# A change to a kernel

A Trainium2 kernel in raw Bass. Each change is traced through the code before it is run; then its result is given, and at the end why.

## The inputs

From the reference program:

~~~python
kernel_name = 'mk_sandwich_d1_jaxref_r4_f5bb2b'
~~~

The reference program's inputs, by name, type and shape:

~~~text
L0_attn_x: float32 [8, 512, 256]
L0_attn_Wqk_t: float32 [256, 256]
L0_attn_Wv_t: float32 [256, 256]
L0_attn_Wo_t: float32 [256, 256]
L0_attn_tau_t: float32 [16, 1, 1]
L0_attn_Wqk_c: float32 [256, 256]
L0_attn_Wv_c: float32 [256, 256]
L0_attn_Wo_c: float32 [256, 256]
L0_attn_tau_c: float32 [8, 1, 1]
L0_attn_ln1_w: float32 [256]
L0_attn_ln1_b: float32 [256]
L0_attn_ln2_w: float32 [256]
L0_attn_ln2_b: float32 [256]
L0_attn_gamma1: float32 [256]
L0_attn_gamma2: float32 [256]
L0_ffn_w_router: float32 [256, 8]
L0_ffn_w1: float32 [8, 256, 1024]
L0_ffn_b1: float32 [8, 1024]
L0_ffn_w2: float32 [8, 1024, 256]
L0_ffn_b2: float32 [8, 256]
~~~

## The kernel

This version passes the check below. Parts that the changes do not touch are left out, as marked.

~~~python
import collections
import math
import struct
from contextlib import ExitStack
import numpy as np
import concourse.bass as bass
from concourse import mybir
B, N, D = 8, 512, 256
H, DH = 16, 16
CH, CDH = 8, 32
NE, HID = 8, 1024
EPS = 1e-5
P = 128
C = N // P
KC = D // P
TOK = B * N
SUB = 256
HALVES = SUB // P
SUBTILES = (2 * TOK + NE * (SUB - 1)) // SUB
PAIRS = 2 * TOK // (2 * SUB)
SINGLES = SUBTILES - 2 * PAIRS
NUNITS = PAIRS + SINGLES
BEGUN = -(-(2 * N * (B - 2) - NE * (2 * SUB - 1)) // (2 * SUB))
LEFT_PAIRS = PAIRS - BEGUN
LEFT = SUBTILES - 2 * BEGUN
BLOCKS = HALVES * SUBTILES
STEPS_E = TOK // SUB
VE = 2 * NE
ROW = D + 4
W1ROW = (D + 1) * HID // P
W2ROW = HID * D // P + D
GROUPS = H // 4
SETS = 2 * GROUPS
UNITS = 4 * SETS
KA = 102
PRE_USES, POST_USES, LATE_USES = 7, 18, 4
# ... lines 37 to 43 stand in the diff
                      ("iota8", 4 * NE), ("region", 4 * NE), ("token", B * C), ("steps", NE * STEPS_E),
                      ("before", VE * VE), ("regions", VE), ("expert_steps", VE), ("unit", LEFT),
                      ("offset", LEFT), ("single", 3 * SINGLES), ("lane", 1), ("lanes", 2 * HALVES),
                      ("dump", BLOCKS)]:
    CONST[_name] = (_at, _width)
    _at += _width
NCONST = _at
VEC = {}
_at = 0
for _name, _width in [("gamma1", D), ("gamma2", D), ("tau_t", H), ("tau_c", 2), ("ln1_w", KC), ("ln1_b", KC),
                      ("ln2_w", KC), ("ln2_b", KC), ("router", KC * NE)]:
    VEC[_name] = (_at, _width)
# ... lines 56 to 62 stand in the diff
           11: ['top'], 13: ['prefix', 'begin']}
STEPS = [name for at in (EARLY_AT, PRE_AT, POST_AT, LATE_AT) for names in at.values() for name in names] + ['tables']
TAIL_AT = {0: [('chan', B - 2)], 2: [('chan_add', B - 2)], 4: [('chan_stats', B - 2)], 7: [('chan_norm', B - 2)],
           9: [('z3t0', B - 2), ('residual', B - 1)], 10: [('z3t1', B - 2)], 11: [('logits', B - 2)], 12: [('soft', B - 2)],
           13: [('top', B - 2)], 16: [('prefix', B - 2)],
           17: [('untok0', B - 1)], 18: [('untok1', B - 1)], 20: [('ontok', B - 1)], 22: [('proj', B - 1)], 25: [('z2', B - 1)],
           26: [('x2t', B - 1)], 28: [('qkc', B - 1)], 30: [('gram', B - 1)], 32: [('dist', B - 1)], 33: [('soft_c', B - 1)],
           36: [('mix', B - 1)], 38: [('weff', B - 1)], 40: [('chan', B - 1)], 42: [('chan_add', B - 1)], 43: [('chan_stats', B - 1)],
           45: [('chan_norm', B - 1)], 47: [('z3t0', B - 1)], 48: [('z3t1', B - 1)], 49: [('logits', B - 1)], 50: [('soft', B - 1)],
           51: [('top', B - 1)], 55: [('prefix', B - 1)], 58: [('tables', B - 1)]}
def schedule(eng, own):
    do = dict.fromkeys(STEPS + ["att", "att_end", "unit0", "drain0", "unit1", "drain1"], lambda *_: None)
    do.update(own)
    def body(b, par, att=True, early=False, pre=False, post=False, late=False, first=False):
        for pos in range(2 * SETS):
            if att:
                do["att"](b, par, pos, first)
            for flag, at, of, of_par in ((post, POST_AT, b - 1, 1 - par), (late, LATE_AT, b - 2, par), (early, EARLY_AT, b + 2, par),
                                         (pre, PRE_AT, b + 1, 1 - par)):
                for name in at.get(pos, []):
                    if flag:
                        do[name](of, of_par)
            if att:
                do["att_end"](b, par, pos, first)
    body(-2, 0, att=False, early=True)
    body(-1, 1, att=False, early=True, pre=True)
    body(0, 0, early=True, pre=True, first=True)
    body(1, 1, early=True, pre=True, post=True)
    with eng.Fori(0, B // 2 - 2) as lap:
# ... lines 92 to 98 left out
def tail(own):
    do = dict.fromkeys(STEPS, lambda *_: None)
# ... lines 101 to 105 left out
def at_least(eng, sem, value):
    if not isinstance(value, int) or value > 0:
        eng.wait_ge(sem, value)
def wait_alone(eng, sem, value, spare):
    eng.wait_ge(sem, value)
    eng.sem_inc(spare, 1)
class Chain:
    def __init__(self, eng, sem, per):
        self.eng, self.sem, self.per, self.n, self.b = eng, sem, per, 0, 0
# ... lines 115 to 120 left out
    def wait(self, spare=None):
        self.eng.wait_ge(self.sem, self.b * self.per + self.n)
        if spare is not None:
            self.eng.sem_inc(spare, 1)
def program(nc, x, weights, vecs, consts, experts1, experts2, out):
# ... lines 126 to 129 left out
    qs = nc.dram_tensor("q_parts", (KC, 3, DH, H // KC, N), bf16, kind="Internal").ap()
    ns = nc.dram_tensor("norm_parts", (3, H, N), bf16, kind="Internal").ap()
# ... lines 132 to 134 left out
    with outer:
# ... lines 136 to 139 left out
        sb, _, sem = make(outer)
        alone = sem("alone")
# ... lines 142 to 152 left out
        def stats(v, chain, src, st, mv, var, signal):
            v.sem_inc(alone, 1)
            for c in range(C):
                chain.did(v.bn_stats(st[:, c, :], src(c)))
            chain.wait(alone)
# ... lines 158 to 162 left out
        sb, pb, sem = make(outer)
# ... lines 164 to 166 left out
        OT = sb("OT", [P, GROUPS, N], f32)
# ... lines 168 to 205 left out
        sb, pb, _ = make(mix)
# ... lines 207 to 211 left out
        QP = sb("QP", [P, KC, 3, N], bf16)
        SQ = sb("SQ", [P, KC, N], f32)
        NF = sb("NF", [H, 2, N], f32)
        NP = sb("NP", [H, 3, N], bf16)
        ZERO = sb("ZERO", [P, C * ROW], f32)
        OPA = sb("OPA", [KA, 2, 8 * N], bf16)
        OPB = sb("OPB", [KA, 2, 8 * N], bf16)
        VA = sb("VA", [P, 2, C, H, 32], f32)
        E = sb("E", [P, 2, 4, 2, N], f32)
        PS = pb("PS", [P, 2, 2, N], f32)
        PO = pb("PO", [P, N], f32)
        PA = pb("PA", [P, N], f32)
        wqk, wv, wo, wqkc, wvt, woc = ([(WA, i) for i in range(2)] + [(WB, i) for i in range(4)])
        def mat(w, k, cols=slice(0, D)):
            tile, i = w
            return tile[:, i, k, cols]
        def vec(name):
            a, w = VEC[name]
            return VV[:, a:a + w]
        x_loaded, v_loaded, w_loaded, x_rest = sem("x_loaded"), sem("v_loaded"), sem("w_loaded"), sem("x_rest")
        setup_done, setup_pool, early_links = sem("setup_done"), sem("setup_pool"), sem("early_links")
        pre_links, post_links = sem("pre_links"), sem("post_links")
        z1_ready, rs_ready = sem("z1_ready"), sem("rs_ready")
        qf_ready, sq_ready, qp_ready, np_ready = sem("qf_ready"), sem("sq_ready"), sem("qp_ready"), sem("np_ready")
        pre_full, pre_free = sem("pre_full"), sem("pre_free")
        post_full = sem("post_full")
# ... lines 238 to 244 stand in the diff
        qc_ready, dg_ready, l_ready, lx_ready, at_ready = (sem("qc_ready"), sem("dg_ready"), sem("l_ready"),
                                                          sem("lx_ready"), sem("at_ready"))
        mb_ready, we_ready, z3_ready, z3t_ready = sem("mb_ready"), sem("we_ready"), sem("z3_ready"), sem("z3t_ready")
        lg_ready, pr_ready, oh_ready, slot_ready = sem("lg_ready"), sem("pr_ready"), sem("oh_ready"), sem("slot_ready")
        table_links = sem("table_links")
        rows_clear, x1_ready, x1_links = sem("rows_clear"), sem("x1_ready"), sem("x1_links")
        half_ready = sem("half_ready")
        sent, rows_free, x1_added = sem("sent"), sem("rows_free"), sem("x1_added")
        var1_ready, root1_ready = sem("var1_ready"), sem("root1_ready")
        var2_ready, root2_ready = sem("var2_ready"), sem("root2_ready")
        var3_ready, root3_ready = sem("var3_ready"), sem("root3_ready")
        begun_ready, tables_ready = sem("begun_ready"), sem("tables_ready")
        w_rest = sem("w_rest")
        post = Chain(None, post_links, STATS + C + 9)
        ends = Chain(None, end_links, 2 * STATS + C)
        late = Chain(None, late_links, 3 * C + 15)
        def emptied(eng, b, j):
            eng.wait_ge(post_free[j % 2], BANK * b + j // 2 + 2)
# ... lines 263 to 278 stand in the diff
                pe.wait_ge(pre_free, PRE_USES * B)
            else:
                pe.wait_ge(pre_free, PRE_USES * (b + BEHIND) + 5)
        def late_bank(b):
            return PB[:, 0, :] if isinstance(b, int) and b >= B - 2 else PA[:, :]
        def bank(b, j):
            if isinstance(b, int) and b == 0 and j in (1, 2):
                return PB[:, j - 1, :]
            return PA[:, :]
        def sync_program(sp):
            xv = x.rearrange("(b p c) e -> b p c e", p=P, c=C)
            sp.dma_start(X[:, 0:C, :], xv[0]).then_inc(x_loaded, 16)
            sp.dma_start(VV[:, :], vecs).then_inc(v_loaded, 16)
            sp.dma_start(KT[:, :], consts).then_inc(v_loaded, 16)
            wview = weights.rearrange("p (w k n) -> p w k n", w=6, k=KC)
            sp.dma_start(WA[:, :, :, :], wview[:, 0:2]).then_inc(w_loaded, 16)
            sp.dma_start(WB[:, :, :, :], wview[:, 2:6]).then_inc(w_rest, 16)
            for b in range(1, B):
                sp.dma_start(X[:, C * b:C * b + C, :], xv[b]).then_inc(x_rest, 16)
            sp.wait_ge(setup_pool, 6)
            def store(b, m):
                wait_alone(sp, qp_ready, KC * b + m + 1, alone)
# ... lines 301 to 317 stand in the diff
                             ZERO[:, :].unsqueeze(1).to_broadcast([P, NE, C * ROW])).then_inc(rows_clear, 16)
            def att(b, par, pos, first):
                if pos == 0:
                    load(b, 1)
                if pos == 9:
                    clear(b)
# ... lines 324 to 331 stand in the diff
        def gpsimd_program(pool):
            g = nc.gpsimd
            two_ones = struct.unpack("<f", struct.pack("<I", 0x3F803F80))[0]
            pool.sem_inc(rows_free, 1)
            g.memset(HALF[:, :, :], -0.5).then_inc(half_ready, 1)
            pool.wait_ge(half_ready, 1)
            g.memset(OPA[6 * DH:KA, :, :].bitcast(f32), two_ones).then_inc(setup_pool, 1)
            pool.wait_ge(setup_pool, 1)
            g.memset(AT[:, :, :], 0.0).then_inc(setup_pool, 1)
            g.memset(ZERO[:, :], 0.0).then_inc(setup_pool, 1)
            g.memset(COUNT[:, :, :], 0.0).then_inc(setup_pool, 1)
            def rest_of_setup():
                pool.wait_ge(z1_ready, 1)
                pool.wait_ge(setup_pool, 4)
                g.memset(OPB[6 * DH:KA, :, :].bitcast(f32), two_ones).then_inc(setup_pool, 1)
                pool.wait_ge(setup_pool, 5)
                g.memset(VA[:, :, :, :, :], 1.0).then_inc(setup_pool, 1)
            do = {}
            def qk(m):
                def step(b, par):
                    pool.wait_ge(qf_ready, KC * b + m + 1)
                    g.tensor_tensor(SQ[:, m, :], QF[:, m, :], QF[:, m, :], ALU.mult).then_inc(sq_ready, 1)
                return step
            do["qk0"], do["qk1"] = qk(0), qk(1)
            def residual(b, par):
                at_least(pool, x1_added, b)
                mus, rss = SM2[:, 4, :], SM2[:, 5, :]
# ... lines 359 to 368 left out
            def prefix(b, par):
                pool.wait_ge(rows_clear, 16 * (b + 1))
                wait_alone(pool, slot_ready, b + 1, alone)
# ... lines 372 to 378 left out
            def norm1(b, par):
                if isinstance(b, int) and b == 0:
                    pool.wait_ge(setup_pool, 4)
                pool.wait_ge(var1_ready, b + 1)
                g.tensor_tensor(SM[:, 3, :, :], SM[:, 0, :, :], HALF[:, 0:2, :], ALU.pow).then_inc(root1_ready, 1)
                if isinstance(b, int) and b == 0:
# ... lines 385 to 394 left out
                end_root(b, 0)
            do["chan"] = chan
            def chan_stats(b, par):
                end_root(b, 1)
            do["chan_stats"] = chan_stats
            return do
        def scalar_program(act):
            a = nc.scalar
            act.wait_ge(half_ready, 1)
            a.activation(WARM[:, :], HALF[:, 0, :], ACT.Exp)
            act.wait_ge(v_loaded, 32)
            do = {}
            def take(b, j):
                act.wait_ge(pre_full, PRE_USES * b + j + 1)
            def takep(b, j):
                act.wait_ge(post_full, POST_USES * b + j + 1)
                return PB[:, j % 2, :]
            def affine(dst, src, w, bias):
                return a.activation(dst, src, ACT.Identity, scale=w, bias=bias)
            def xt(k):
                def step(b, par):
                    take(b, k)
                    affine(XT[:, k, :], bank(b, k), vec("ln1_w")[:, k:k + 1], vec("ln1_b")[:, k:k + 1]).then_inc(pre_free, 1)
                return step
            do["xt0"], do["xt1"] = xt(0), xt(1)
            def qk(m):
                def step(b, par):
# ... lines 422 to 428 stand in the diff
            do["qk0"], do["qk1"] = qk(0), qk(1)
            def vv(i):
                def step(b, par):
                    take(b, 5 + i)
                    at_least(act, pv_done, SETS * (b - 1))
                    if isinstance(b, int) and b == 0:
# ... lines 435 to 448 stand in the diff
            do["ontok"] = ontok
            def x2t(b, par):
                for k in range(KC):
                    affine(X2T[:, k, :], takep(b, 8 + k), vec("ln2_w")[:, k:k + 1], vec("ln2_b")[:, k:k + 1]
                           ).then_inc(post_free[k], 1)
            do["x2t"] = x2t
            def qkc(b, par):
                for i in range(2):
                    a.copy(QC[:, 2 * i:2 * i + 2, :], takep(b, 10 + i).rearrange("p (c e) -> p c e", c=2)
                           ).then_inc(post_free[i], 1)
            do["qkc"] = qkc
            def mixc(b, par):
                a.copy(MB[:, :, :], takep(b, 14).rearrange("p (k e) -> p k e", k=2)).then_inc(post_free[0], 1)
            do["mix"] = mixc
            def weff(b, par):
                a.copy(WE[:, :, :], takep(b, 15).rearrange("p (k e) -> p k e", k=2)).then_inc(post_free[1], 1)
            do["weff"] = weff
            def z3t(k):
                def step(b, par):
                    act.wait_ge(late_full, LATE_USES * b + k + 1)
                    a.copy(Z3T[:, k, :], late_bank(b)).then_inc(late_free, 1)
                return step
            do["z3t0"], do["z3t1"] = z3t(0), z3t(1)
            def att(b, par, pos, first):
                s = pos // 2
                if first and pos == 0:
                    act.wait_ge(setup_done, 1)
                if pos % 2 == 0:
                    at_least(act, pv_done, SETS * b + s - 1)
                for i in range(2):
                    h = 2 * (pos % 2) + i
                    u = 4 * s + h
                    act.wait_ge(s_full, UNITS * b + u + 1)
# ... lines 482 to 484 left out
            def evacuate(b, g):
                act.wait_ge(pv_done, SETS * b + 2 * g + 2)
                if g == 0:
                    at_least(act, post_full, POST_USES * (b - 1) + C)
                a.copy(OT[:, g, :], PO[:, :]).then_inc(po_read, 1)
            def att_end(b, par, pos, first):
                if pos % 4 == 1:
                    if pos > 1:
                        evacuate(b, pos // 4 - 1)
                    elif not first:
                        evacuate(b - 1, GROUPS - 1)
            do["att_end"] = att_end
            do["drain1"] = lambda b, par: evacuate(b, GROUPS - 1)
# ... lines 498 to 508 left out
        def vector_program(dve):
            v = nc.vector
            post.eng = ends.eng = late.eng = dve
            for i in range(2):
                dve.sem_inc(post_free[i], 1)
            def scales():
# ... lines 515 to 523 left out
                dve.wait_ge(setup_pool, 6)
            early = Chain(dve, early_links, 2 * C + 2)
            pre = Chain(dve, pre_links, 2 * KC + 3)
            def take(b, j):
                dve.wait_ge(pre_full, PRE_USES * b + j + 1)
# ... lines 529 to 534 left out
            def norm1(b, par):
                early.at(b)
                if isinstance(b, int) and b == 0:
                    dve.wait_ge(x_loaded, 16)
                if isinstance(b, int) and b == 1:
                    dve.wait_ge(x_rest, 16 * (B - 1))
                var = SM[:, 0, :, :]
                dve.sem_inc(alone, 1)
                for c in range(C):
                    early.did(v.bn_stats(ST[:, c, :], X[:, ds(C * b + c, 1), :].rearrange("p a e -> p (a e)")))
                early.wait(alone)
# ... lines 546 to 551 left out
                early.wait()
            do["norm1"] = norm1
            def z1(b, par):
                r = SM[:, 3, :, :]
                dve.wait_ge(root1_ready, b + 1)
                at_least(dve, pre_full, PRE_USES * (b - 1) + 2)
                for c in range(C):
                    i = v.tensor_scalar(Z1[:, c:c + 1, :], xs(b, c), MV[:, c, 0:1], r[:, 1, c:c + 1],
                                        ALU.subtract, ALU.mult)
                i.then_inc(z1_ready, 1)
                v.tensor_copy(RS[:, ds(C * b, C)], r[:, 0, :]).then_inc(rs_ready, 1)
                if isinstance(b, int) and b == 0:
                    scales()
            do["z1"] = z1
            def qk(m):
                def step(b, par):
                    if m == 0:
                        pre.at(b)
                    dve.wait_ge(pre_free, PRE_USES * b + 3 + m)
                    pre.did(v.tensor_tensor(QR[:, m, :], QF[:, m, :], QP[:, m, 0, :], ALU.subtract))
                    pre.wait()
                    pre.did(v.tensor_copy(QP[:, m, 1, :], QR[:, m, :]))
                    pre.wait()
                    v.tensor_tensor(QP[:, m, 2, :], QR[:, m, :], QP[:, m, 1, :], ALU.subtract).then_inc(qp_ready, 1)
                return step
            do["split0"], do["split1"] = qk(0), qk(1)
            def sq(b, par):
# ... lines 579 to 584 stand in the diff
                pre.wait()
                pre.did(v.tensor_copy(NP[:, 1, :], NF[:, 1, :]))
                pre.wait()
                v.tensor_tensor(NP[:, 2, :], NF[:, 1, :], NP[:, 1, :], ALU.subtract).then_inc(np_ready, 1)
            do["sq"] = sq
            def untok(half):
                def step(b, par):
                    if half == 0:
                        post.at(b)
                    for c in (2 * half, 2 * half + 1):
                        ps = takep(b, c).rearrange("p (h e) -> p h e", e=32)
                        post.did(v.reciprocal(REC[:, c, :], ps[:, :, DH]))
                        post.wait()
                        v.tensor_tensor(ON[:, c, :].rearrange("p (h e) -> p h e", e=DH), ps[:, :, 0:DH],
                                        REC[:, c, :].unsqueeze(2).to_broadcast([P, H, DH]), ALU.mult).then_inc(post_free[c % 2], 1)
                return step
            do["untok0"], do["untok1"] = untok(0), untok(1)
            def post_stats(src):
                stats(v, post, src, ST2, MV2[:, 0, :, :], SM2[:, 0, :], var2_ready)
            def end_stats(src):
                stats(v, ends, src, ST2, MV2[:, 1, :, :], SM2[:, 1, :], var3_ready)
            def post_root(b):
                dve.wait_ge(root2_ready, b + 1)
                return MV2[:, 0, :, :], SM2[:, 3, :]
            def end_root(b, n):
                dve.wait_ge(root3_ready, 2 * b + n + 1)
                return MV2[:, 1, :, :], SM2[:, 2, :]
            def proj(b, par):
                dve.wait_ge(x1_ready, 2 * (b + 1))
                dve.sem_inc(alone, 1)
# ... lines 615 to 627 left out
            def gram(b, par):
                v.tensor_copy(GS[:, :, :], takep(b, 12)[:, 0:2 * P].rearrange("p (k e) -> p k e", k=2)).then_inc(post_free[0], 1)
                emptied(dve, b, 12)
                v.tensor_tensor(DG[:, :, :], GS[:, :, :], const("ident").unsqueeze(1).to_broadcast([P, 2, P]),
# ... lines 632 to 702 left out
            def top(b, par):
# ... lines 704 to 709 left out
                late.wait(alone)
                for c in range(C):
                    late.did(v.max(TOP[:, c, :], PR[:, c, :]))
                late.wait(alone)
# ... lines 714 to 731 left out
                for c in range(C):
                    late.did(v.tensor_tensor(COUNT[:, c + 1, :], COUNT[:, c, :], PX[:, 1, c, :], ALU.add))
                    late.wait()
                late.did(v.tensor_tensor(RK[:, 0, :, :], COUNT[:, 0:C, :], PX[:, 0, :, :], ALU.add))
                late.wait()
                late.did(v.tensor_copy(COUNT[:, 0, :], COUNT[:, C, :]))
                late.did(v.tensor_tensor(RK[:, 0, :, :], RK[:, 0, :, :],
                                         const("region").rearrange("p (c e) -> p c e", e=NE), ALU.add))
                late.wait()
                for k in range(2):
                    late.did(v.tensor_tensor(RK[:, 1 + k, :, :], RK[:, 0, :, :], OH[:, k, :, :], ALU.mult))
                late.wait()
                late.did(v.reduce_sum(SF[:, :, :], RK[:, 1:3, :, :], AX.X))
                late.wait()
                v.tensor_copy(SLOT[:, :, :], SF[:, :, :]).then_inc(slot_ready, 1)
            do["prefix"] = prefix
            def begin(b, par):
                if isinstance(b, int) and b == B - 3:
                    fill_begun(nc, dve, table_links, begun_ready, COUNT, const, QR[:, :, :].rearrange("p k n -> p (k n)"), TAKEN, tables)
            do["begin"] = begin
            def rest(b, par):
                fill_tables(nc, dve, table_links, tables_ready, COUNT, TAKEN, const,
                            OT[:, :, :].rearrange("p g n -> p (g n)"), tables)
            do["tables"] = rest
            return do
        def tensor_program(pe):
# ... lines 758 to 763 stand in the diff
                else:
                    at_least(pe, pre_free, PRE_USES * b + j)
                if j == 5:
                    at_least(pe, late_free, LATE_USES * (b - BEHIND) + 4)
                return bank(b, j)
            def give_late(b, j):
                if j == 0:
                    others_emptied(pe, b)
                at_least(pe, late_free, LATE_USES * b + j)
                return late_bank(b)
            def givep(b, j):
                pe.wait_ge(post_free[j % 2], BANK * b + j // 2 + 1)
                return PB[:, j % 2, :]
            do = {}
            def pv(b, par, s, jc):
                g, jp = s // 2, s % 2
                if jc == 0:
                    pe.wait_ge(e_ready, UNITS * b + 4 * s + 4)
                    if s == 0:
                        pe.wait_ge(pre_free, PRE_USES * (b + 1))
                    if jp == 0:
                        at_least(pe, po_read, GROUPS * b + g)
                for h in range(4):
                    i = t.matmul(PO[32 * h:32 * h + 32, :], VA[:, par, 2 * jp + jc, 4 * g + h, :],
                                 E[:, s % 2, h, jc, :], start=(jp == 0 and jc == 0), stop=(jp == 1 and jc == 1))
                if jc == 1:
                    i.then_inc(pv_done, 1)
            def att(b, par, pos, first):
                s = pos // 2
                m = s // (SETS // 2)
                if pos % GROUPS == 0:
                    pe.wait_ge(op_loaded[pos // GROUPS], LOADS * (b + 1))
                for i in range(2):
                    h = 2 * (pos % 2) + i
                    u = 4 * s + h
                    at_least(pe, e_ready, UNITS * b + u - 1)
# ... lines 800 to 804 left out
                    ins.then_inc(s_full, 1)
# ... lines 806 to 814 left out
            def xt(k):
                def step(b, par):
                    pe.wait_ge(z1_ready, b + 1)
                    ps = give(b, k)
                    for c in range(C):
                        i = t.transpose(ps[:, c * P:c * P + P], Z1[:, c, k * P:k * P + P], ident)
                    i.then_inc(pre_full, 1)
                return step
            do["xt0"], do["xt1"] = xt(0), xt(1)
            def qk(m):
                def step(b, par):
                    ps = give(b, 2 + m)
                    if isinstance(b, int) and b == 0:
# ... lines 828 to 830 left out
                    i.then_inc(pre_full, 1)
                return step
            do["qk0"], do["qk1"] = qk(0), qk(1)
            def sq(b, par):
                ps = give(b, 4)
                for m in range(KC):
                    pe.wait_ge(sq_ready, KC * b + m + 1)
                    i = t.matmul(ps[0:H, :], const("indicator")[:, H * m:H * m + H], SQ[:, m, :], start=(m == 0), stop=(m == KC - 1))
                i.then_inc(pre_full, 1)
            do["sq"] = sq
            def vv(i):
                def step(b, par):
# ... lines 843 to 848 left out
                    ins.then_inc(pre_full, 1)
                return step
            do["v0"], do["v1"] = vv(0), vv(1)
            def untok(half):
                def step(b, par):
                    pe.wait_ge(po_read, GROUPS * (b + 1))
                    if isinstance(b, int) and b == B - 1:
                        pe.wait_ge(late_free, LATE_USES * b)
                    for c in (2 * half, 2 * half + 1):
                        ps = givep(b, c)
                        for g in range(GROUPS):
                            i = t.transpose(ps[:, g * P:g * P + P], OT[:, g, c * P:c * P + P], ident)
# ... lines 861 to 863 left out
            def ontok(b, par):
                emptied(pe, b, 2)
                emptied(pe, b, 3)
                for m in range(KC):
                    ps = givep(b, 4 + m)
                    for c in range(C):
                        i = t.transpose(ps[:, c * P:c * P + P], ON[:, c, m * P:m * P + P], ident)
# ... lines 871 to 881 left out
            def proj(b, par):
                if isinstance(b, int) and b == 0:
# ... lines 884 to 888 left out
            def x2t(b, par):
                pe.wait_ge(z2_ready, b + 1)
                for k in range(KC):
                    ps = givep(b, 8 + k)
                    for c in range(C):
                        i = t.transpose(ps[:, c * P:c * P + P], Z2[:, c, k * P:k * P + P], ident)
# ... lines 895 to 938 left out
            do["chan"] = chan
            def z3t(k):
                def step(b, par):
                    pe.wait_ge(z3_ready, b + 1)
                    ps = give_late(b, k)
                    for c in range(C):
                        i = t.transpose(ps[:, c * P:c * P + P], PAY[:, c, k * P:k * P + P], ident)
                    i.then_inc(late_full, 1)
                return step
            do["z3t0"], do["z3t1"] = z3t(0), z3t(1)
            def logits(b, par):
                pe.wait_ge(late_free, LATE_USES * b + KC)
                ps = give_late(b, 2)
                for c in range(C):
                    for k in range(KC):
                        i = t.matmul(ps[:, c * NE:c * NE + NE], Z3T[:, k, c * P:c * P + P], vec("router")[:, k * NE:k * NE + NE],
                                     start=(k == 0), stop=(k == KC - 1))
                i.then_inc(late_full, 1)
            do["logits"] = logits
            def prefix(b, par):
                pe.wait_ge(oh_ready, b + 1)
                ps = give_late(b, 3)
                sel = OH[:, 2, :, :].rearrange("p c e -> p (c e)")
                t.matmul(ps[:, 0:C * NE], const("lower"), sel, start=True, stop=True)
                t.matmul(ps[:, C * NE:2 * C * NE], const("ones"), sel, start=True, stop=True).then_inc(late_full, 1)
            do["prefix"] = prefix
# ... lines 965 to 971 stand in the diff
            experts = stage2(nc, make(apart), tables, tables_ready, const, rows, ys, experts1, experts2, begun)
            block = apart.enter_context(nc.Block())
            @block.sync
            def _(sp):
                schedule(sp, sync_program(sp))
                experts.sync(sp)
            @block.gpsimd
            def _(pool):
                do = gpsimd_program(pool)
                units = experts.gpsimd(pool, do)
                schedule(pool, do)
                units()
            @block.scalar
            def _(act):
                do = scalar_program(act)
                units = experts.scalar(act, do)
                schedule(act, do)
                units()
            @block.vector
            def _(dve):
                do = vector_program(dve)
                units = experts.vector(dve, do)
                schedule(dve, do)
                units()
            @block.tensor
            def _(pe):
# ... lines 998 to 1013 left out
def fill_begun(nc, dve, table_links, begun_ready, COUNT, const, free, TAKEN, tables):
# ... lines 1015 to 1028 left out
    over, full, start, ends = take(NE, most), take(NE), take(NE), take(NE)
# ... lines 1030 to 1057 left out
    dve.sem_inc(begun_ready, 1)
# ... lines 1059 to 1061 left out
    S, at = LEFT, [0]
# ... lines 1063 to 1080 left out
    over, count, kinds = take(NE, STEPS_E), take(NE), take(VE)
# ... lines 1082 to 1091 left out
    used, whole, from_pair = take(1), start[:, NE:NE + 1], take(1)
# ... lines 1093 to 1139 left out
def stage2(nc, made, tables, tables_ready, const, rows, ys, experts1, experts2, begun):
# ... lines 1141 to 1144 left out
    sb, pb, sem = made
# ... lines 1146 to 1166 left out
    Y = sb("Y", [P, 2, TB, D], f32)
    PH = pb("PH", [P, BANKS, WIDE], f32)
    PY = pb("PY", [P, TB, D], f32)
    PT = pb("PT", [P, WIDE], f32)
    x_gathered = [sem("x_gathered0"), sem("x_gathered1")]
    w1_loaded, w2_loaded = sem("w1_loaded"), sem("w2_loaded")
    y_sent = [sem("y_sent0"), sem("y_sent1")]
    w1_hi, w1_lo, w2_hi, w2_lo = sem("w1_hi"), sem("w1_lo"), sem("w2_hi"), sem("w2_lo")
    b1_ready, g_ready, b2_ready = sem("b1_ready"), sem("g_ready"), sem("b2_ready")
    xt_full, x_hi, x_lo, note_links = sem("xt_full"), sem("x_hi"), sem("x_lo"), sem("note_links")
    h_full, h_raw, h_hi, h_lo = sem("h_full"), sem("h_raw"), sem("h_hi"), sem("h_lo")
    y_region, y_ready = sem("y_region"), sem("y_ready")
    NOTES = 6
    def turn_blocks(t):
        return sum(blocks_of(u) for u in range(t % 2, t + 1, 2))
    def piece(tile, q):
        return tile[:, q * PIECE:(q + 1) * PIECE]
    def region(part, j):
        return HP[:, part, j * WIDE:(j + 1) * WIDE]
    def chunks_per_group(t):
        return HC // groups_of(t)
    def width(t):
        return blocks_of(t) * P
    def chunk_free(t, c):
        return first_group(t) + c // chunks_per_group(t) + 1
    def first_slot(t):
        return sum(groups_of(u) + HC for u in range(t))
# ... lines 1194 to 1200 stand in the diff
            row = nc.sync.value_load(WI[0:1, t:t + 1], min_val=0, max_val=(NE - 1) * P)
            if t >= 1:
                sp.wait_ge(b1_ready, t)
                sp.wait_ge(w1_lo, PIECES * t)
            sp.dma_start(WG1[:, :], experts1[bass.ds(row, P), :]).then_inc(w1_loaded, 16)
            if t == 0:
                sp.wait_ge(begun["s_full"], UNITS * B)
                sp.wait_ge(begun["rows_clear"], 16 * B)
            if t >= 1:
                sp.wait_ge(b2_ready, t)
                sp.wait_ge(w2_lo, PIECES * t)
            sp.dma_start(WG2[:, :], experts2[bass.ds(row, P), :]).then_inc(w2_loaded, 16)
    def gpsimd(pool, do):
        g = nc.gpsimd
        at_slot = tail(do)
        def gather_rows(t):
# ... lines 1217 to 1223 stand in the diff
                pool.wait_ge(tables_ready, 1)
            if t >= 2:
                pool.wait_ge(xt_full, KC * (t - 1))
                pool.wait_ge(g_ready, t - 1)
            for i in range(blocks_of(t)):
                b = first_block(t) + i
                g.indirect_dma_start(out=XG[:, t % 2, i, :], out_offset=None, in_=rows,
                                     in_offset=IND(ap=RI[:, b // HALVES, b % HALVES:b % HALVES + 1], axis=0)
                                     ).then_inc(x_gathered[t % 2], 16)
        def send(t):
            pool.wait_ge(y_ready, first_block(t + 1))
            for i in range(blocks_of(t)):
                g.indirect_dma_start(out=ys, out_offset=IND(ap=DI[:, t % 2, i:i + 1], axis=0),
                                     in_=Y[:, t % 2, i, :], in_offset=None).then_inc(y_sent[t % 2], 16)
        def weigh_bias(t):
            n = blocks_of(t)
            pool.wait_ge(g_ready, t + 1)
            pool.wait_ge(w2_loaded, 16 * (t + 1))
            if t == 0:
                pool.wait_ge(begun["pv_done"], SETS * B)
            if t >= 2:
                pool.wait_ge(y_ready, first_block(t - 1))
            g.tensor_tensor(BW[:, t % 2, 0:n, :], WG2[:, HC * D:].unsqueeze(1).to_broadcast([P, n, D]),
                            G[:, t % 2, 0:n].unsqueeze(2).to_broadcast([P, n, D]), ALU.mult).then_inc(b2_ready, 1)
        def begin(b, par):
            if isinstance(b, int) and b == B - 3:
# ... lines 1250 to 1276 left out
    def scalar(act, do):
# ... lines 1278 to 1280 left out
            act.wait_ge(xt_full, KC * t + k + 1)
            if t >= 1 and k == 0:
                act.wait_ge(h_full, first_group(t))
            a.copy(XP[:, 0, k, 0:width(t)], PT[:, 0:width(t)]).then_inc(x_hi, 1)
        def bias(t):
            act.wait_ge(w1_loaded, 16 * (t + 1))
            a.copy(B1[:, :], WG1[:, KC * HID:]).then_inc(b1_ready, 1)
        def first_hi(t, n):
            q = PIECE_ORDER[n]
            a.copy(piece(W1P[:, 0, :], q), piece(WG1, q)).then_inc(w1_hi, 1)
        def second_hi(t, q):
            if q == 0:
                act.wait_ge(w2_loaded, 16 * (t + 1))
            if t >= 1:
                act.wait_ge(y_region, chunk_free(t - 1, 2 * q + 1))
            a.copy(piece(W2P[:, 0, :], q), piece(WG2, q)).then_inc(w2_hi, 1)
        def hidden(t, j):
            n, u = chunks_per_group(t), first_group(t) + j
            if j == 0:
                act.wait_ge(b1_ready, t + 1)
            act.wait_ge(h_full, u + 1)
            for k in range(n):
                r = PH[:, u % BANKS, k * width(t):(k + 1) * width(t)]
                last = a.activation(r, r, ACT.Gelu_apprx_tanh, bias=B1[:, n * j + k:n * j + k + 1])
            last.then_inc(h_raw, 1)
            act.wait_ge(h_raw, u + 1)
            if t >= 1:
# ... lines 1308 to 1314 stand in the diff
            turned(0, 0)
        do["unit0"] = unit0
        do["unit1"] = lambda *_: turned(0, 1)
        def units():
            for q in range(PIECES):
                second_hi(0, q)
            for t in range(NUNITS):
                for j in range(groups_of(t)):
                    hidden(t, j)
                    at_slot(first_slot(t) + j)
                for c in range(HC):
                    if t + 1 < NUNITS:
                        if c == 0:
                            turned(t + 1, 0)
                            bias(t + 1)
                        if c < PIECES:
                            first_hi(t + 1, c)
                        if c == PIECES:
                            turned(t + 1, 1)
                        if c % 2 == 1:
                            second_hi(t + 1, c // 2)
                    at_slot(first_slot(t) + groups_of(t) + c)
        return units
    def vector(dve, do):
        v = nc.vector
        at_slot = tail(do)
        notes = Chain(dve, note_links, NOTES)
# ... lines 1342 to 1388 left out
        def unit0(*_):
# ... lines 1390 to 1393 left out
        def unit1(*_):
# ... lines 1395 to 1420 left out
    def tensor(pe, do):
# ... lines 1422 to 1441 left out
        def turn(t, k):
            if k == 0:
                pe.wait_ge(x_gathered[t % 2], 16 * turn_blocks(t))
            at_least(pe, x_lo, KC * t + k)
            for i in range(blocks_of(t)):
                last = m.transpose(PT[:, i * P:i * P + P], XG[:, t % 2, i, k * P:k * P + P], const("ident"))
            last.then_inc(xt_full, 1)
        def second(t, c):
# ... lines 1450 to 1453 left out
            if c == 0 and t == 0:
                pe.wait_ge(begun["po_read"], GROUPS * B)
# ... lines 1456 to 1467 left out
        def unit0(*_):
            pe.wait_ge(begun["pre_free"], PRE_USES * B)
            pe.wait_ge(begun["late_free"], LATE_USES * (B - 2))
            turn(0, 0)
        do["unit0"] = unit0
        do["unit1"] = lambda *_: turn(0, 1)
# ... lines 1474 to 1487 left out
def stage3(nc, make, X, const, ys, out):
# ... lines 1489 to 1495 left out
    with ctx:
        sb, pb, sem = make(ctx)
# ... lines 1498 to 1503 left out
        S = pb("S", [P, SLOTS, C, D], f32)
# ... lines 1505 to 1511 left out
        def done(i):
            return sum(n for _, _, n in CHUNKS[:i])
        @block.sync
        def _(sp):
            for b in range(B):
                sp.dma_start(YC[:, b, :, :, :].rearrange("p k c e -> p k (c e)"), yv[b]).then_inc(loaded[b], 16)
            for i, (b, c, n) in enumerate(CHUNKS):
                sp.wait_ge(added, i + 1)
                sp.dma_start(ov[b][:, c:c + n, :], T[:, b, c:c + n, :]).then_inc(stored, 16)
            sp.wait_ge(stored, 16 * len(CHUNKS))
        @block.tensor
        def _(pe):
            m = nc.tensor
            for _ in range(WARM_UPS):
                m.matmul(S[:, SLOTS - 1, C - 1, 0:P], const("ident"), const("ident"), start=True, stop=True)
            for i, (b, c, n) in enumerate(CHUNKS):
# ... lines 1528 to 1530 left out
                for a in range(c, c + n, 2):
                    for k in range(2):
                        last = m.matmul(S[:, b % SLOTS, a:a + 2, :].rearrange("p c e -> p (c e)"), const("ident"),
# ... lines 1534 to 1536 left out
        def _(pool):
# ... lines 1538 to 1547 left out
        def _(dve):
# ... lines 1549 to 1573 left out
        def _(act):
# ... lines 1575 to 1579 left out
def constants():
# ... lines 1581 to 1585 left out
    put("ident", p == q)
# ... lines 1587 to 1605 left out
def kernel(**inputs):
    import concourse.bacc as bacc
    from concourse.bass_utils import run_bass_kernel_spmd
    g = {k.split("_", 2)[2]: np.asarray(v) for k, v in inputs.items()}
# ... lines 1610 to 1639 left out
~~~

## The check

Each version is built for the chip and then run in the instruction-level simulator with its race detector on. The run must end, and the outputs must be finite and agree with the reference within bounds. A version can fail by a data race, a semaphore race, a deadlock, NaN or inf, wrong values, a read of memory that it has not written, or a refusal by the build. The simulator fills memory that was never written with NaN and refuses most reads of bytes that still belong to an earlier tile. The race detector takes semaphore waits and drains, with what follows from them, as order. Queue order serves between TensorE's matmuls and transposes, except in the row-tile case below; on another engine it does not order a compute instruction's write after an earlier compute instruction's read, whatever the distance. It also counts as data races, when nothing orders them, two engines on one PSUM bank and 32-partition quadrant, reads included; two matmuls from different row tiles of one tiling mode into one bank and quadrant; and two Pool instructions in which different Q7 cores both read or both write the same 16 partitions, the cores being counted from each operand's start partition. A wait on an engine's compute instruction covers its earlier compute instructions. Most reads of SBUF or PSUM bytes last written under another tensor's name are refused, padding included.

## Change 1, to the kernel above

~~~diff
--- before.py
+++ after.py
@@ -37,7 +37,8 @@
 BEHIND = 3
 BANK = POST_USES // 2
 LOADS = 16 * 11
-STORES = 16 * (3 * KC + 1)
+PARTS = 16 * 3
+SPARE = 8
 CONST = {}
 _at = 0
 for _name, _width in [("ident", P), ("lower", P), ("ones", P), ("neg_half", P), ("indicator", 2 * H),
@@ -56,7 +57,7 @@
     _at += _width
 NVEC = _at
 EARLY_AT = {8: ['norm1'], 9: ['z1']}
-PRE_AT = {0: ['xt0'], 1: ['xt1'], 2: ['qk0'], 3: ['qk1'], 4: ['split0'], 6: ['split1', 'sq'], 14: ['v0'], 15: ['v1']}
+PRE_AT = {0: ['xt0'], 1: ['xt1'], 2: ['qk0'], 3: ['qk1'], 4: ['split0'], 6: ['sq', 'split1'], 14: ['v0'], 15: ['v1']}
 POST_AT = {2: ['residual', 'untok0'], 3: ['untok1'], 4: ['ontok'], 5: ['proj'], 6: ['z2'], 8: ['x2t'], 9: ['qkc'], 10: ['gram'],
            11: ['dist'], 12: ['soft_c'], 14: ['mix'], 15: ['weff']}
 LATE_AT = {0: ['chan'], 1: ['chan_add'], 4: ['chan_stats'], 5: ['chan_norm'], 7: ['z3t0'], 8: ['z3t1'], 9: ['logits'], 10: ['soft'],
@@ -238,7 +239,7 @@
         late_full, late_free, late_links = sem("late_full"), sem("late_free"), sem("late_links")
         end_links = sem("end_links")
         post_free = [sem("post_free0"), sem("post_free1")]
-        q_written = sem("q_written")
+        q_stored, n_stored = [sem("q_stored0"), sem("q_stored1")], sem("n_stored")
         op_loaded = [sem(f"op_loaded{g}") for g in range(GROUPS)]
         s_full, e_ready, pv_done, po_read = sem("s_full"), sem("e_ready"), sem("pv_done"), sem("po_read")
         on_ready, otn_ready, z2_ready, x2t_ready = sem("on_ready"), sem("otn_ready"), sem("z2_ready"), sem("x2t_ready")
@@ -263,16 +264,18 @@
         def operand(tile, g):
             first = g % 2 * 4
             return tile[:, g // 2, :].rearrange("p (h n) -> p h n", h=H // KC)[:, first:first + 4]
-        def load_keys(eng, g):
+        def load_keys(eng, b, g):
             a, first = operand(OPA, g), g % 2 * 4
             v = qs[g // 2].rearrange("k d h n -> (k d) h n")[:, first:first + 4]
             for at, parts in ((0, 3), (3, 2), (5, 1)):
                 eng.dma_start(a[DH * at:DH * (at + parts)], v[0:DH * parts]).then_inc(op_loaded[g], 16)
+            eng.wait_ge(n_stored, 16 * (b + 1))
             eng.dma_start(a[6 * DH:6 * DH + 3], ns[:, 4 * g:4 * g + 4, :]).then_inc(op_loaded[g], 16)
-        def load_queries(eng, g):
+        def load_queries(eng, b, g):
             o, first = operand(OPB, g), g % 2 * 4
             for at, part in ((5, 2), (4, 1), (3, 1), (2, 0), (1, 0), (0, 0)):
                 eng.dma_start(o[DH * at:DH * at + DH], qs[g // 2][part][:, first:first + 4]).then_inc(op_loaded[g], 16)
+            eng.wait_ge(n_stored, 16 * (b + 1))
             eng.dma_start(o[6 * DH + 3:6 * DH + 6], ns[:, 4 * g:4 * g + 4, :]).then_inc(op_loaded[g], 16)
         def others_emptied(pe, b):
             if isinstance(b, int) and b + BEHIND >= B:
@@ -301,17 +304,17 @@
                 for g in (2 * m, 2 * m + 1):
                     at_least(sp, op_loaded[g], LOADS * b)
                 for k in range(3):
-                    sp.dma_start(qs[m][k].rearrange("d h n -> h d n"), QP[:, m, k, :]).then_inc(q_written, 16)
+                    sp.dma_start(qs[m][k].rearrange("d h n -> h d n"), QP[:, m, k, :]).then_inc(q_stored[m], 16)
             def store_norms(b):
                 at_least(sp, np_ready, b + 1)
-                sp.dma_start(ns.rearrange("x h n -> h x n"), NP[:, :, :]).then_inc(q_written, 16)
+                sp.dma_start(ns.rearrange("x h n -> h x n"), NP[:, :, :]).then_inc(n_stored, 16)
             def load(b, m):
-                wait_alone(sp, q_written, STORES * (b + 1), alone)
+                wait_alone(sp, q_stored[m], PARTS * (b + 1), alone)
                 at_least(sp, s_full, UNITS * b - UNITS // 2 * (1 - m))
                 for g in (2 * m, 2 * m + 1):
-                    load_keys(sp, g)
                     if not (isinstance(b, int) and b == 0 and g == 0):
-                        load_queries(sp, g)
+                        load_keys(sp, b, g)
+                        load_queries(sp, b, g)
             def clear(b):
                 sp.dma_start(rows.rearrange("(e b p r) f -> b p e (r f)", e=NE, b=B, p=P)[ds(b, 1)]
                              .rearrange("a p e f -> (a p) e f"),
@@ -324,8 +327,11 @@
             do = {"att": att}
             def sq(b, par):
                 store(b, 0)
+                store_norms(b)
+                if isinstance(b, int) and b == 0:
+                    sp.wait_ge(q_stored[0], PARTS)
+                    load_queries(sp, b, 0)
                 store(b, 1)
-                store_norms(b)
                 load(b, 0)
             do["sq"] = sq
             return do
@@ -422,7 +428,7 @@
                     take(b, 2 + m)
                     at_least(act, sq_ready, KC * b)
                     at_least(act, qp_ready, KC * b)
-                    at_least(act, q_written, STORES * b)
+                    at_least(act, q_stored[m], PARTS * b)
                     a.copy(QF[:, m, :], bank(b, 2 + m)).then_inc(qf_ready, 1)
                     a.copy(QP[:, m, 0, :], bank(b, 2 + m)).then_inc(pre_free, 1)
                 return step
@@ -435,14 +441,11 @@
                         act.wait_ge(setup_pool, 6)
                     a.copy(VA[:, par, 2 * i:2 * i + 2, :, 0:DH],
                            PA[:, :].rearrange("p (c h d) -> p c h d", c=2, h=H)).then_inc(pre_free, 1)
+                    if isinstance(b, int) and b == 0 and i == 1:
+                        act.wait_ge(q_stored[0], PARTS)
+                        load_keys(act, b, 0)
                 return step
             do["v0"], do["v1"] = vv(0), vv(1)
-            def sq(b, par):
-                if isinstance(b, int) and b == 0:
-                    act.wait_ge(q_written, STORES)
-                    act.wait_ge(setup_pool, 6)
-                    load_queries(act, 0)
-            do["sq"] = sq
             def ontok(b, par):
                 for m in range(KC):
                     a.copy(OTN[:, m, :], takep(b, 4 + m)).then_inc(post_free[m], 1)
@@ -579,6 +582,7 @@
                 take(b, 4)
                 v.tensor_copy(NF[:, 0, :], PA[0:H, :]).then_inc(pre_free, 1)
                 dve.wait_ge(pre_free, PRE_USES * b + 5)
+                at_least(dve, n_stored, 16 * b)
                 pre.did(v.tensor_copy(NP[:, 0, :], NF[:, 0, :]))
                 pre.wait()
                 pre.did(v.tensor_tensor(NF[:, 1, :], NF[:, 0, :], NP[:, 0, :], ALU.subtract))
@@ -758,6 +762,8 @@
             t = nc.tensor
             ident = const("ident")
             pe.wait_ge(v_loaded, 32)
+            for _ in range(SPARE):
+                t.matmul(PO[:, 0:P], ident, ident, start=True, stop=True)
             def give(b, j):
                 if isinstance(b, int) and b == 0 and j < 4:
                     at_least(pe, pre_free, KC if j >= KC else 0)
@@ -965,7 +971,7 @@
             return do
         tables = (RI, WI, OK, DUMP, FE)
         mix.close()
-        begun = dict(begun_ready=begun_ready, pre_full=pre_full, pre_free=pre_free, q_written=q_written, s_full=s_full,
+        begun = dict(begun_ready=begun_ready, pre_full=pre_full, pre_free=pre_free, q_stored=q_stored, n_stored=n_stored, s_full=s_full,
                      rows_clear=rows_clear, pv_done=pv_done, po_read=po_read, late_free=late_free)
         apart = ExitStack()
         with apart:
@@ -1194,7 +1200,9 @@
     def sync(sp):
         sp.wait_ge(begun["begun_ready"], 1)
         sp.wait_ge(begun["pre_full"], PRE_USES * B)
-        sp.wait_ge(begun["q_written"], STORES * B)
+        for m in range(KC):
+            sp.wait_ge(begun["q_stored"][m], PARTS * B)
+        sp.wait_ge(begun["n_stored"], 16 * B)
         for t in range(NUNITS):
             if t == BEGUN:
                 sp.wait_ge(tables_ready, 1)
@@ -1217,7 +1225,9 @@
             if t == 0:
                 pool.wait_ge(begun["begun_ready"], 1)
                 pool.wait_ge(begun["pre_full"], PRE_USES * B)
-                pool.wait_ge(begun["q_written"], STORES * B)
+                for m in range(KC):
+                    pool.wait_ge(begun["q_stored"][m], PARTS * B)
+                pool.wait_ge(begun["n_stored"], 16 * B)
             if t == 1:
                 pool.wait_ge(begun["rows_clear"], 16 * B)
             if t == BEGUN:
@@ -1308,7 +1318,9 @@
                 act.wait_ge(y_region, first_group(t - 1) + j + 1)
             a.copy(region(0, j), PH[:, u % BANKS, :]).then_inc(h_hi, 1)
         def unit0(*_):
-            act.wait_ge(begun["q_written"], STORES * B)
+            for m in range(KC):
+                act.wait_ge(begun["q_stored"][m], PARTS * B)
+            act.wait_ge(begun["n_stored"], 16 * B)
             bias(0)
             for n in range(PIECES):
                 first_hi(0, n)
~~~

### Trace

**Step 1. The diff in order.**
- `STORES` goes; `PARTS = 48` and `SPARE = 8` come.
- `PRE_AT` position 6 turns from `split1, sq` into `sq, split1`.
- `q_written` becomes `q_stored[0]`, `q_stored[1]` and `n_stored`.
- `load_keys` and `load_queries` take `b` and wait for `n_stored` before the `ns` read.
- SP `store`, `store_norms` and `load` use the new semaphores. For b = 0, g = 0, `load` skips both keys and queries.
- SP `sq` now runs `store(b, 0)`, `store_norms(b)`, (queries of group 0 at b = 0), `store(b, 1)`, `load(b, 0)`.
- ACT `qk` waits `q_stored[m]`. ACT `sq` goes, and ACT `v1` at b = 0 loads the keys of group 0.
- DVE `sq` gains a wait on `n_stored`.
- PE gains eight matmuls into `PO[:, 0:P]`.
- `begun` and stage 2's three waiters take the new names.

**Step 2. Semaphore counts.** Each `store(b, m)` issues three DMAs of 16, so `q_stored[m]` reaches 48(b+1), which is `PARTS * (b + 1)`. `store_norms` issues one, so `n_stored` reaches 16(b+1). The next `store(b+1, m)` comes on SP after `load(b, m)` has waited for the full count, and `store_norms(b+1)` comes after `load(b, 0)` has waited for `n_stored`. So no later increment can fill an earlier wait. Stage 2 waits for 48·8 twice and 16·8, which are the final values. `op_loaded[g]` gains 4 DMAs from the keys and 7 from the queries, 176 in all, which equals `LOADS`. This holds for g = 0 at b = 0 too, with 4 from ACT and 7 from SP.

**Step 3. Does the swap of `sq` and `split1` block anything?** DVE `sq(b)` takes `pre_full` 7b+5 and then waits `pre_free` 7b+5. PE reaches its bank 4 at `pre_free` 7b+4, that is after ACT's `qk1` copy, and it needs `sq_ready` from Pool, which needs only `qf_ready`. None of these needs `split1`. SP waits `qp_ready` 2b+1 (split0), then `np_ready` b+1 (sq), then `qp_ready` 2b+2 (split1), the same order in which DVE now runs them. The `pre` chain counts 2+3+2 = 7 in either order, and its base is set in `split0` at position 4. No cycle.

**Step 4. b = 0, group 0.** In the body for b = -1 at position 6, SP stores part 0 and the norms, waits `q_stored[0]` 48, and loads the queries into OPB. SP had waited `setup_pool` 6 before its schedule, so the memset of OPB is complete. ACT loads the keys at position 15; at b = 0 it waits `setup_pool` 6 in the same step family, and that covers the OPA memset. PE first waits `op_loaded[0]` at position 0 of b = 0, after its own `v1`, which is all that ACT needs. Both the data and the progress hold.

**Step 5. QP and NP reuse.** ACT `qk(m)` overwrites `QP[:, m, 0]` after `q_stored[m]` 48b, so the earlier stores of that half have read it. `split(m)` on DVE follows via `pre_free`. DVE writes NP only after `n_stored` 16b. Those SBUF reuses are closed.

**Step 6. The spare matmuls.** `ident` lies in KT, and `pe.wait_ge(v_loaded, 32)` covers VV and KT. The output is 128 fp32 columns of one PSUM bank, legal for TensorE. The later `pv` matmuls overwrite PO with `start=True` on the same engine, and they contract over all 128 rows, so there are no differing row tiles. ACT reads PO only after `pv_done`. The eight matmuls leave no value behind.

**Step 7. DRAM reuse of `qs`.** `store(b, m)` still carries `at_least(sp, op_loaded[g], LOADS * b)` for g in (2m, 2m+1), and the loads of those groups are the only readers of `qs[m]`. That write after read is closed.

**Step 8. DRAM reuse of `ns`.** `store_norms(b)` writes all of `ns`, all 16 heads. Its readers are all four groups, each with `ns[:, 4 * g:4 * g + 4, :]`, once for keys and once for queries. Its own wait is only `np_ready`. Before the change it followed `store(b, 1)`, so SP had passed `op_loaded` for groups 0, 1 (in `store(b, 0)`) and 2, 3 (in `store(b, 1)`). Now only `store(b, 0)` stands ahead of it, so groups 2 and 3 are not waited for. Does something else order them?

First trip, body b = 0:
- Position 0, SP: `load(0, 1)` issues groups 2 and 3, including four reads of `ns` over heads 8 to 15, each adding to `op_loaded[2]` or `op_loaded[3]`.
- Position 6, SP: `sq(1)` runs `store(1, 0)`, which waits `qp_ready` 3 and `op_loaded[0]`, `op_loaded[1]` at 176. Then `store_norms(1)` waits `np_ready` 2 and writes `ns`.

**Step 9. Is there an indirect order through `np_ready`?** It comes from DVE `sq(1)`, which rests on PE's `sq` at position 6. PE waits `op_loaded[pos // GROUPS]` when `pos % GROUPS == 0`: group 0 at position 0, group 1 at 4, group 2 at 8, group 3 at 12. At position 6 it has waited for groups 0 and 1 only. DVE's new `n_stored` wait covers the previous store, not its readers. `q_stored` in ACT `qk` likewise covers stores. The `s_full` wait in `load(0, 1)` precedes the reads. The printed waits on `op_loaded[2]` and `op_loaded[3]` are PE's at positions 8 and 12 and SP's in `store(1, 1)`, all after the norm store.

**Step 10. Does the SP queue itself order them?** The Trainium skill's DMA page says that nothing orders DMAs across the 16 engines, and that the ordering available is the completion semaphore. The read has 3 partitions outermost and the store 16 heads, so their split over the engines differs too. The write of `ns` for b+1 is therefore unordered with the reads of heads 8 to 15 for b. This recurs each trip: in a middle lap, `load(3, 1)` against `store_norms(4)`; the last is `load(6, 1)` against `store_norms(7)`.

**Step 11. Weighing.** Counts, progress and SBUF reuse hold. The order of `ns` is missing on every schedule, first at batch 1. In simulated time the reads, issued six positions earlier, may well be over, so values would probably be right; a detector that goes by semaphores would still report it. The forecast is a data race on `norm_parts`, with some doubt only over whether the detector credits order within one DMA queue.

Verdict before the run: it fails with a data race (chance of passing: 8 in 100).

### Result

The version failed with a data race.

~~~text
RaceCondition: Single-core race (core 0)
WRITE(norm_parts) without proper synchronization with prior op READ(norm_parts) that updates op_loaded2 to 176, but this WRITE only waited on op_loaded2 >= 0. Both are SDMA packets (numbered per (queue, engine) ring, over the whole run, in the order their producers registered them): prior is packets on HWDGE queue of SP (qSPDynamicHW) engines 0,1,2 (#47 on engine 0); current is packets on HWDGE queue of SP (qSPDynamicHW) engines 0,1,2,3,4,5,6,7,8,9,10,11,12,13,14,15 (#62 on engine 0): the two DMAs spray these bytes over their engines differently (or the simulator does not know which engine mov [cut]
Prior Instruction I-115 :  SP DMACopy wait:S[n_stored]>=16 out=[dt.bfloat16@OPB_set+815104:[[8192, 3], [1, 2048]]] in=[dt.bfloat16@norm_parts_set+4096:[[8192, 3], [1, 2048]]] queue=qSPDynamicHW mode=Copy oob_is_err=True cce_op=AluOpType.bypass single_packet=False ant_dge_precooked=True  update:S[op_loaded2]+=16
Current Instruction I-137 :  SP DMACopy wait:S[np_ready]>=2 out=[dt.bfloat16@norm_parts_set:[[512, 16], [8192, 3], [1, 512]]] in=[dt.bfloat16@NP_set:[[1536, 16], [512, 3], [1, 512]]] queue=qSPDynamicHW mode=Copy oob_is_err=True cce_op=AluOpType.bypass single_packet=False ant_dge_precooked=True  update:S[n_stored]+=16
~~~

## Trying a fix

Step 8 already found this fault. I-115, a read of `norm_parts` from element 4096 that raises `op_loaded2` to 176, is group 2's; I-137 is `store_norms(1)`, waiting only on `np_ready` 2. The store needs groups 2 and 3 finished, while `store(b, 0)` covers 0 and 1.

~~~diff
--- before.py
+++ after.py
@@ -307,4 +307,6 @@
                     sp.dma_start(qs[m][k].rearrange("d h n -> h d n"), QP[:, m, k, :]).then_inc(q_stored[m], 16)
             def store_norms(b):
+                for g in range(2, GROUPS):
+                    at_least(sp, op_loaded[g], LOADS * b)
                 at_least(sp, np_ready, b + 1)
                 sp.dma_start(ns.rearrange("x h n -> h x n"), NP[:, :, :]).then_inc(n_stored, 16)
~~~

Before `store_norms(b)`, SP now has the full counts of all four groups through batch b-1, so every `ns` read is complete. `load(b - 1, 1)` issues groups 2 and 3 at position 0, before this wait at position 6, so no cycle arises. At b = 0 the wait is skipped. No count changes. The remaining risk is a hidden second fault, from the swapped `split1` or a left-out line; the printed chains look closed. Chance of passing: 88 in 100.

The patched version passed the check.

The run confirms that the wait on groups 2 and 3 closes the reported race and that no second fault or deadlock shows under the check; the patched version was not run on a chip. The patch cures the fault. The counts that it waits for also cover the `qs` loads of groups 2 and 3, but `store(b, 1)`, next on SP, waits for the same counts anyway. It gives up only the norm store's freedom to run before those loads end; its place ahead of `store(b, 1)` stays. The printed code shows no other place to mend.

## Why change 1 failed

Two DMAs on one queue may be spread over several engines, and by the Trainium skill's DMA page nothing orders them across engines; only the full completion count does. Before the change the norm store borrowed that count for groups 2 and 3 from `store(b, 1)`, which ran ahead of it. By the same rule a chip could overwrite norms still being read; how often is not run.

The trace in hindsight. The forecast of a data race was right. Steps 8 to 10 decided it.

Two side remarks are false. Step 9, "The `s_full` wait in `load(0, 1)` precedes the reads": the value there is 32·0 − 16·0 = 0, and `at_least` emits no wait for 0. Step 4, "its own `v1`, which is all that ACT needs": ACT also waits for `q_stored[0]` at 48 and, in `load_keys`, for `n_stored` at 16; both come from SP's stores at position 6, so progress holds.

The result settles the doubt of step 11: sharing SP's queue gave no order to this pair. Its guess that values would be right is not run.

To carry over. When a DMA write is moved ahead of other code on its issuing engine, list every earlier reader of its bytes and check that each is still ordered before it: by a wait for the reader's completion, by an explicit drain for a compute read, or by what follows from these, or, for a DMA read, by the ring where both use the same queue of the same DMA engine for those bytes. Waits that it had borrowed from the code it overtook no longer count.
